# A change to a kernel

A Trainium2 kernel in Tile. Each change is traced through the code before it is run; then its result is given, and at the end why.

## The inputs

From the reference program:

~~~python
kernel_name = 'mk_seq_preln_d2_jaxref_r8_551a5b'
~~~

The reference program's inputs, by name, type and shape:

~~~text
L0_attn_x: float32 [4, 512, 128]
L0_attn_norm_m_w: float32 [128]
L0_attn_in_proj_w: float32 [512, 128]
L0_attn_conv_w: float32 [256, 1, 4]
L0_attn_conv_b: float32 [256]
L0_attn_x_proj_w: float32 [33, 256]
L0_attn_dt_w: float32 [256, 1]
L0_attn_dt_b: float32 [256]
L0_attn_A_log: float32 [256, 16]
L0_attn_D_skip: float32 [256]
L0_attn_out_proj_w: float32 [128, 256]
L0_attn_norm_attn_w: float32 [128]
L0_attn_q_w: float32 [128, 128]
L0_attn_k_w: float32 [64, 128]
L0_attn_v_w: float32 [64, 128]
L0_attn_o_w: float32 [128, 128]
L0_attn_norm_ffn_w: float32 [128]
L0_attn_gate_w: float32 [341, 128]
L0_attn_up_w: float32 [341, 128]
L0_attn_down_w: float32 [128, 341]
L0_ffn_W_fc: float32 [512, 128]
L0_ffn_ln_w: float32 [512]
L0_ffn_ln_b: float32 [512]
L0_ffn_W_proj: float32 [128, 512]
L1_attn_W_in: float32 [128, 512]
L1_attn_conv_w: float32 [4, 1, 256]
L1_attn_conv_b: float32 [256]
L1_attn_W_x: float32 [256, 96]
L1_attn_W_dt: float32 [64, 256]
L1_attn_b_dt: float32 [256]
L1_attn_A_log: float32 [256, 16]
L1_attn_D: float32 [256]
L1_attn_W_out: float32 [256, 128]
L1_ffn_router_w: float32 [128, 8]
L1_ffn_router_b: float32 [8]
L1_ffn_w1: float32 [8, 128, 1024]
L1_ffn_w2: float32 [8, 512, 128]
~~~

## The kernel

This version passes the check below. Parts that the changes do not touch are left out, as marked.

~~~python
import bisect
import math
import re
from contextlib import ExitStack
import concourse.bass as bass
import concourse.tile as tile
from concourse import mybir
from concourse._compat import with_exitstack
F32 = mybir.dt.float32
I32 = mybir.dt.int32
BF16 = mybir.dt.bfloat16
U32 = mybir.dt.uint32
AF = mybir.ActivationFunctionType
ALU = mybir.AluOpType
AX = mybir.AxisListType
PSUM = bass.MemoryType.PSUM
DRAM = bass.MemoryType.DRAM
P = 128
B, T, D = 4, 512, 128
NT = T // P
INNER, NB = 256, 2
NS, KC = 16, 4
DTR1 = 64
HEADS, HD = 4, 32
FFN = 341
FCH = [(0, 128), (128, 128), (256, 85)]
HID, NHC = 512, 4
E, EF = 8, 512
GROUPS = ((0, 1), (2,), (3,))
NR = max(len(g) for g in GROUPS) * NT
NX = NT + E - 1
NG = 2
LATE = 2
SCL, OFF, PROB, NUM = D, D + 1, D + 2, D + 3
XW = D + 4
SCALE = HD ** -0.5
NEG = -1e30
_WIDTHS = [
# ... lines 39 to 47 left out
NV = _at
class Slot:
    def __init__(self, make, ring, bufs):
        self.make, self.ring, self.bufs = make, ring, bufs
        self.real, self.left, self.free, self.placed, self.turn = None, 0, 0.0, False, None
        self.reads, self.writes, self.sums, self.filling = [], [], [], True
class View:
    def __init__(self, slot, shape, box, dims, path=()):
        self.slot, self.shape, self.box, self.dims, self.path = slot, list(shape), box, dims, path
    def to(self, shape, name, *args, **k):
        return View(self.slot, shape, self.box, None, self.path + ((name, args, k),))
# ... lines 59 to 72 left out
    def rearrange(self, pattern, **sizes):
        left, right = (re.findall(r"\(([^)]*)\)|(\S+)", s) for s in pattern.split("->"))
        left, right = ([(a or b).split() for a, b in s] for s in (left, right))
        for names, n in zip(left, self.shape):
            known = math.prod(sizes.get(m, 1) for m in names)
            for m in names:
                sizes.setdefault(m, n // known)
        return self.to([math.prod(sizes[m] for m in names) for names in right], "rearrange", pattern, **sizes)
    def unsqueeze(self, at):
        return self.to(self.shape[:at] + [1] + self.shape[at:], "unsqueeze", at)
    def to_broadcast(self, shape):
        return self.to(shape, "to_broadcast", shape)
    def bitcast(self, dtype):
        return self.to(self.shape, "bitcast", dtype)
    def partition_broadcast(self, n):
        return self.to([n] + self.shape, "partition_broadcast", n)
    def real(self):
        v = self.slot.real
        for name, args, k in self.path:
            v = getattr(v, name)(*args, **k)
        return v
class Op:
    def __init__(self, engine, emit, cost, now):
        self.engine, self.emit, self.cost, self.now = engine, emit, cost, now
        self.deps, self.users, self.slots, self.table, self.bytes = set(), [], [], None, 0
        self.scatter, self.done = None, None
def real(v):
    if isinstance(v, View):
        return v.real()
    if isinstance(v, Op):
        return v.done
    return v
def width(v):
    return math.prod(v.shape[1:])
class Queue:
    def __init__(self, plan, name):
        self.plan, self.name = plan, name
    def __getattr__(self, what):
        return lambda *args, **k: self.plan.call(self.name, what, args, k)
class Plan:
    ENGINES = {
# ... lines 114 to 116 left out
    TABLES = {AF.Exp: "exp", AF.Ln: "exp", AF.Silu: "silu", AF.Gelu: "gelu"}
    SETS = {"exp": "natural_log_exp_and_others", "silu": "silu_and_others", "gelu": "gelu_and_others"}
    SWITCH = 1.35
    SPAN, BUSY = 3.4, 1.3
    def __init__(self, nc, tc):
        self.nc, self.tc, self.ops, self.now, self.made = nc, tc, [], 0.0, {}
        for e in self.ENGINES:
            setattr(self, e, Queue(self, e))
    def tile(self, pool, shape, dtype, tag, name, bufs):
        slot = Slot(lambda: pool.tile(shape, dtype, tag=tag, name=name, bufs=bufs), (pool.name, tag), bufs)
        slot.dtype = dtype
        if tag != "mm":
            slot.turn = self.made[slot.ring] = self.made.get(slot.ring, -1) + 1
        return View(slot, shape, tuple((0, n) for n in shape), list(range(len(shape))))
    def add(self, engine, emit, outs, ins, cost, after=()):
# ... lines 132 to 151 left out
        after = k.pop("after", ())
        out = k["out"] if "out" in k else args[0]
        outs = [v for v in (out, k.get("accum_out")) if isinstance(v, View)]
        rest = [v for v in list(args) + list(k.values()) if isinstance(v, View) and v is not out]
# ... lines 156 to 196 left out
    def order(self):
# ... lines 198 to 200 left out
        for i, op in enumerate(self.ops):
            op.key, op.wait, op.at = (op.now, i), len(op.deps), 0.0
            for d in op.deps:
                d.users.append(op)
# ... lines 205 to 271 left out
    def issue(self):
        table, pool, group = None, None, None
        fixed = {t for e, t in self.ENGINES.items() if e != "gpsimd"}
        with self.tc.manual_schedule(engines=fixed):
            for op in self.order():
                for s in op.slots:
                    if s.real is None:
                        s.real = s.make()
                if op.table and op.table != table:
                    table = op.table
                    self.nc.scalar.preload_act_table_set(self.SETS[table])
                if op.engine != "gpsimd":
                    op.done = op.emit()
                    continue
                if not (op.scatter and pool is not None and pool[-1].scatter == op.scatter):
                    group = pool
                    pool = []
                with ExitStack() as stack:
                    for o in group or ():
                        stack.enter_context(self.tc.issue_after(o.done.ins))
                    op.done = op.emit()
                pool.append(op)
class Net:
    def __init__(self, ctx, tc, a, out):
        self.tc, self.a, self.out = tc, a, out
        self.nc = self.plan = Plan(tc.nc, tc)
        def pool(name, bufs, **k):
            p = ctx.enter_context(tc.tile_pool(name=name, bufs=bufs, **k))
            return lambda shape, dtype, tag, name, bufs=bufs: self.plan.tile(p, shape, dtype, tag, name, bufs)
# ... lines 301 to 311 left out
    def c(self, name, shape, dtype=F32):
        return self.const(shape, dtype, tag=name, name=name)
    def t4(self, name, bufs=2):
        return self.tok([P, NT, D], F32, tag=name, name=name, bufs=bufs)
    def ft(self, name, shape, bufs=2, tag=None):
        return self.feat(shape, F32, tag=tag or name, name=name, bufs=bufs)
    def big(self, name, shape):
        return self.ft(name, shape, tag="big")
    def mm(self, name):
        return self.p_mm([P, T], F32, tag="mm", name=name)
    def mm4(self, name):
        return self.p_mm([P, NT, D], F32, tag="mm", name=name)
    def sm(self, name, shape, bufs=2):
        return self.small(shape, F32, tag=name, name=name, bufs=bufs)
    def vec(self, name):
        at, w = COLS[name]
        return self.vecs[:, at:at + w]
    def load(self, name, shape, view=None):
        t = self.c(f"w_{name}", shape)
        self.nc.sync.dma_start(out=t, in_=self.a[name] if view is None else view)
        return t
    def rows(self, name, chunks):
        w = self.a[name].shape[1]
        return self.load(name, [P, chunks, w], self.a[name].rearrange("(c p) n -> p c n", p=P))
# ... lines 336 to 341 left out
        self.ident = self.c("ident", [P, P])
# ... lines 343 to 377 left out
    def setup_rest(self):
# ... lines 379 to 423 left out
        self.before = self.c("before", [P, P], BF16)
# ... lines 425 to 451 left out
        self.sorted, self.filled = [], []
        for k, rows in enumerate(GROUPS):
            n = len(rows) * NT + E - 1
            d = self.dram([n * P, XW], F32, tag=f"sorted{k}", name=f"sorted{k}", bufs=1)
            for j in range(0, n, NX):
                m = min(NX, n - j)
                self.filled.append(nc.sync.dma_start(
                    out=d[j * P:(j + m) * P, :].rearrange("(j p) d -> p j d", p=P), in_=zero[:, :m, :]
                ))
            self.sorted.append(d)
    def projections(self, layer, win, dtr):
        nc = self.nc
        self.wz.append(self.load(f"z{layer}", [D, INNER], self.a[win][:, INNER:]))
        wx = self.ft("raw_in", [D, INNER], tag="pr", bufs=4)
        nc.sync.dma_start(out=wx, in_=self.a[win][:, :INNER])
        row = self.big("raw_cw", [P, KC, INNER])
        nc.sync.dma_start(
            out=row.rearrange("p k n -> p (k n)"), in_=self.a["cw_rows"][layer].partition_broadcast(P)
        )
        w = self.c(f"taps{layer}", [P, KC, INNER])
        nc.vector.tensor_tensor(w, row, wx.unsqueeze(1).to_broadcast([P, KC, INNER]), ALU.mult)
        self.taps.append(w)
        bc = self.ft("raw_bc", [P, NB, 2 * NS], tag="qT", bufs=1)
# ... lines 475 to 477 left out
        for at in (0, 64, 96):
            nc.gpsimd.tensor_copy(w[:, :, at:at + NS], bc[:, :, 0:NS])
        nc.gpsimd.tensor_copy(w[:, :, 32:32 + NS], bc[:, :, NS:2 * NS])
        self.wbc.append(w)
        down = self.ft("raw_down", [DTR1, INNER], tag="pr", bufs=4)
        up = self.ft("raw_up", [DTR1, INNER], tag="pr", bufs=4)
        nc.sync.dma_start(out=down[:dtr], in_=self.a[f"down{layer}"])
        nc.sync.dma_start(out=up[:dtr], in_=self.a[f"up{layer}"])
        ps = self.mm("step_ps").rearrange("p (c n) -> p c n", c=NB)
        for c in range(NB):
            nc.tensor.matmul(
                ps[:, c, :], lhsT=down[:dtr, c * P:(c + 1) * P], rhs=up[:dtr], start=True, stop=True
            )
        w = self.c(f"step{layer}", [P, NB, INNER])
        nc.scalar.copy(w, ps)
        self.step.append(w)
    def ternary(self, name, raw, shape):
        nc = self.nc
        col = self.c(f"abs_{name}", [P, 1])
        nc.vector.tensor_reduce(
            col, raw, AX.X if len(shape) == 2 else AX.XY, ALU.add, apply_absolute_value=True
        )
        ps = self.mm(f"abs_ps_{name}")
        nc.tensor.matmul(ps[:, 0:1], lhsT=self.ones[:, 0:1].to_broadcast([P, P]), rhs=col, start=True, stop=True)
        thr = self.c(f"thr_{name}", [P, 1])
        nc.vector.tensor_scalar(thr, ps[:, 0:1], 0.5 / (D * HID), 0.5e-6, ALU.mult, ALU.add)
        nthr = self.c(f"nthr_{name}", [P, 1])
        nc.vector.tensor_scalar(nthr, thr, -1.0, None, ALU.mult)
        low = self.big(f"low_{name}", shape)
        nc.vector.tensor_scalar(low, raw, nthr, None, ALU.is_lt)
        w = self.c(f"tern_{name}", shape)
        nc.vector.scalar_tensor_tensor(w, raw, thr, low, ALU.is_gt, ALU.subtract)
        return w
    def load_x(self, b):
        self.rows_x[b] = self.tok([P, NT, XW], F32, tag="x", name=f"x_{b}", bufs=B)
        self.x[b] = self.rows_x[b][:, :, :D]
        self.nc.sync.dma_start(out=self.x[b], in_=self.a["x"][b].rearrange("(t p) d -> p t d", p=P))
    def rstd(self, name, var, eps, r=None):
        nc = self.nc
        r = self.sm("r", [P, NT], bufs=4) if r is None else r
        ve = self.sm("ve", [P, NT], bufs=4)
        nc.gpsimd.tensor_scalar(ve, var, eps, None, ALU.add)
        nc.gpsimd.tensor_tensor(r, ve, self.nhalf, ALU.pow)
        return r
    def moments(self, name, parts):
        nc = self.nc
        mv = self.sm("mv", [P, NT, 2], bufs=4)
        for t, part in enumerate(parts):
            st = self.sm("st", [P, 6], bufs=4)
            nc.vector.bn_stats(st, part)
            nc.vector.bn_aggr(mv[:, t, :], st)
        return mv
    def shifted(self, y, x, mean, r, off=None):
        nc = self.nc
        off = self.sm("nm_r", [P, NT], bufs=4) if off is None else off
        nc.vector.scalar_tensor_tensor(off, mean, -1.0, r, ALU.mult, ALU.mult)
        for t in range(NT):
            nc.scalar.activation(
                y[:, t, :], x[:, t, :], AF.Identity, bias=off[:, t:t + 1], scale=r[:, t:t + 1]
            )
        return y
    def layernorm(self, name, x):
        mv = self.moments(name, [x[:, t, :] for t in range(NT)])
        return self.shifted(self.t4("ln"), x, mv[:, :, 0], self.rstd(name, mv[:, :, 1], 1e-5))
    def two_norms(self, x):
        nc = self.nc
        mv = self.moments("in", [x[:, t, :] for t in range(NT)])
        r = self.rstd("in", mv[:, :, 1], 1e-5)
        ms = self.sm("ms", [P, NT])
        nc.vector.tensor_tensor(ms, r, r, ALU.mult)
        nc.vector.tensor_tensor(ms, ms, mv[:, :, 1], ALU.mult)
        rr = self.rstd("m", ms, 1e-6)
        nc.vector.tensor_tensor(rr, rr, r, ALU.mult)
        y = self.shifted(self.t4("ln"), x, mv[:, :, 0], rr)
        return self.shifted(self.t4("h", bufs=4), x, mv[:, :, 0], r), y
    def rmsnorm(self, name, x):
        nc = self.nc
        ss = self.sm("ss", [P, NT], bufs=4)
        y = self.t4("ln")
        for t in range(NT):
            nc.scalar.activation(y[:, t, :], x[:, t, :], AF.Square, scale=D ** -0.5, accum_out=ss[:, t:t + 1])
        r = self.rstd(name, ss, 1e-6)
        for t in range(NT):
            nc.scalar.activation(y[:, t, :], x[:, t, :], AF.Identity, scale=r[:, t:t + 1])
        return y
    def transposed(self, x, scale=None, to=None):
        nc = self.nc
        ps = self.mm("tp")
        for t in range(NT):
            nc.tensor.transpose(ps[:, t * P:(t + 1) * P], x[:, t, :], self.ident)
        y = self.ft("xT", [P, T]) if to is None else to
        if scale is None:
            nc.scalar.copy(y, ps)
        else:
            nc.scalar.activation(y, ps, AF.Identity, scale=scale)
        return y
    def front(self, b, layer, x, scale=None):
        nc = self.nc
        cb, db = (self.vec(f"{n}{layer}") for n in ("cb", "db"))
        taps, wz, step = self.taps[layer], self.wz[layer], self.step[layer]
        xpad = self.xpad[self.fronts % 2]
        self.fronts += 1
        xT = self.transposed(x, scale, to=xpad[:, KC - 1:])
        yield
        xs = self.ft("xs", [P, NB, T])
        sz = self.ft("sz", [P, NB, T])
        conv, gate, back = [], [], self.backs[self.fronts - 3:self.fronts - 2] if self.fronts > 2 else []
        for c in range(NB):
# ... lines 586 to 591 left out
            conv.append(ps)
            yield
        for c, ps in enumerate(conv):
            nc.scalar.activation(xs[:, c, :], ps, AF.Silu, bias=cb[:, c:c + 1])
        for c in range(NB):
            ps = self.mm("z_ps")
            nc.tensor.matmul(ps, lhsT=wz[:, c * P:(c + 1) * P], rhs=xT, start=True, stop=True)
            gate.append(ps)
        for c, ps in enumerate(gate):
            nc.scalar.activation(sz[:, c, :], ps, AF.Silu)
        yield
        ps = self.mm("bc_ps")
        for c in range(NB):
            nc.tensor.matmul(
                ps, lhsT=self.wbc[layer][:, c, :], rhs=xs[:, c, :], start=(c == 0), stop=(c == NB - 1)
            )
        crow = self.ft("crow", [P, T], tag="f", bufs=2)
        nc.scalar.copy(crow[32:32 + NS, :], ps[32:32 + NS, :])
        cd = self.dram([NS, T], F32, tag="cd", name="cd")
        nc.sync.dma_start(out=cd, in_=crow[32:32 + NS, :])
        parts = self.feat([P, T], BF16, tag="parts", name="parts")
        rest = self.ft("rest", [P, T], tag="f", bufs=2)
        nc.scalar.copy(parts, ps)
        nc.vector.tensor_tensor(rest[64:, :], ps[64:, :], parts[64:, :], ALU.subtract)
        nc.vector.tensor_copy(parts[64:, :], rest[64:, :])
        nc.vector.tensor_tensor(parts[96:, :], rest[96:, :], parts[96:, :], ALU.subtract)
        yield
        delta = self.ft("delta", [P, NB, T])
        du = self.ft("du", [P, NB, T])
        v, e = du, self.ft("sp_e", [P, NB, T], bufs=1)
        for c in range(NB):
            ps = self.mm("dl_ps")
            for i in range(NB):
                nc.tensor.matmul(
                    ps, lhsT=step[:, i, c * P:(c + 1) * P], rhs=xs[:, i, :],
                    start=(i == 0), stop=(i == NB - 1),
                )
            nc.scalar.activation(v[:, c, :], ps, AF.Identity, bias=db[:, c:c + 1])
            nc.scalar.activation(e[:, c, :], ps, AF.Abs, bias=db[:, c:c + 1])
        yield
        nc.scalar.activation(e, e, AF.Exp, scale=-1.0)
        nc.scalar.activation(delta, e, AF.Ln, bias=1.0)
        nc.vector.scalar_tensor_tensor(v, v, 0.0, e, ALU.max, ALU.add)
        nc.gpsimd.tensor_tensor(delta, delta, e, ALU.subtract)
        nc.vector.scalar_tensor_tensor(e, e, -0.5, e, ALU.mult, ALU.mult)
        nc.vector.scalar_tensor_tensor(delta, delta, 0.0, e, ALU.min, ALU.max)
        nc.gpsimd.tensor_tensor(delta, v, delta, ALU.add)
        nc.gpsimd.tensor_tensor(du, delta, xs, ALU.mult)
        yield
        self.m[b] = xs, sz, delta, du, parts, cd
    def scan_states(self, b, layer):
        nc = self.nc
        xs, sz, delta, du, parts, cd = self.m[b]
        skip, neg_a = self.skip[layer], self.neg_a[layer]
        jobs = [(c, n) for c in range(NB) for n in range(0, NS, NG)]
        fed = {}
        added = layer == 0 or b < 2
        def feed(k):
            c, n = jobs[k]
            b_n = []
            for i in range(NG):
                t = self.p_b([P, T], F32, tag="b_n", name="b_n")
                nc.tensor.matmul(
                    t, lhsT=self.sel[:, n + i:n + i + 1].to_broadcast([P, P]), rhs=parts,
                    start=True, stop=True,
                )
                b_n.append(t)
            da = self.decay[k % 3]
            for i in range(NG):
                nc.scalar.activation(
                    da[:, i, 1:], delta[:, c, 1:], AF.Exp,
                    scale=neg_a[:, c * NS + n + i:c * NS + n + i + 1],
                )
            rep = self.scan([P, NG, T], F32, tag="rep", name="rep", bufs=3)
# ... lines 666 to 670 left out
        def drain(k):
            c, n = jobs[k]
            if n == 0:
                y[c] = self.p_y([P, T], F32, tag="y", name="y")
                nc.tensor.matmul(y[c], lhsT=skip[:, c, :], rhs=xs[:, c, :], start=True, stop=False)
            hs = done[k]
            for i in range(1 if added else NG):
                last = n + NG == NS and (added or i == NG - 1)
                nc.tensor.matmul(y[c], lhsT=self.ident, rhs=hs[:, i, :], start=False, stop=last)
            if n + NG == NS:
                nc.vector.tensor_tensor(xs[:, c, :], sz[:, c, :], y[c], ALU.mult)
        y, done = {}, {}
        feed(0)
        for k, (c, n) in enumerate(jobs):
            if k + 1 < len(jobs):
                feed(k + 1)
            b_n, da, rep = fed.pop(k)
            hs = self.scan([P, NG, T], F32, tag="hs", name="hs", bufs=4)
            for i, t in enumerate(b_n):
                nc.vector.tensor_tensor(t, t, du[:, c, :], ALU.mult)
                nc.vector.tensor_tensor_scan(hs[:, i, :], da[:, i, :], t, 0.0, ALU.mult, ALU.add)
            by = nc.vector if b + layer == B and k >= len(jobs) - LATE else nc.gpsimd
            by.tensor_tensor(hs, hs, rep, ALU.mult)
            if added:
                nc.gpsimd.tensor_tensor(hs[:, 0, :], hs[:, 0, :], hs[:, 1, :], ALU.add)
            done[k] = hs
            drain(k)
            yield
    def back(self, b, layer):
        nc = self.nc
        xs = self.m[b][0]
        wout = self.wout0 if layer == 0 else self.wout1
        po = self.mm4("out_ps")
        for t in range(NT):
            for c in range(NB):
                nc.tensor.matmul(
                    po[:, t, :], lhsT=xs[:, c, t * P:(t + 1) * P], rhs=wout[:, c, :],
                    start=(c == 0), stop=(c == NB - 1),
                )
        return po
    def front0(self, b):
        self.h[b], x = self.two_norms(self.x[b])
        yield
        yield from self.front(b, 0, x, self.vec("norm_m"))
    def scan0(self, b):
        yield from self.scan_states(b, 0)
    def back0(self, b):
        h = self.h[b]
        self.backs.append(self.nc.vector.tensor_tensor(h, h, self.back(b, 0), ALU.add))
    def attention(self, b):
        nc = self.nc
        h = self.h[b]
        x = self.rmsnorm("a", h)
        xT = self.transposed(x, self.vec("norm_a"))
        qT = self.ft("qT", [P, T], bufs=1)
        ps = self.mm("q_ps")
        nc.tensor.matmul(ps, lhsT=self.wq, rhs=xT, start=True, stop=True)
        nc.scalar.mul(qT, ps, SCALE)
        kT = self.ft("kT", [P, T], bufs=1)
        ps = self.mm("k_ps")
        nc.tensor.matmul(ps, lhsT=self.wk.rearrange("p h d -> p (h d)"), rhs=xT, start=True, stop=True)
        nc.scalar.copy(kT, ps)
        v = self.v
        ps = self.mm4("v_ps")
        for t in range(NT):
            nc.tensor.matmul(
                ps[:, t, :2 * HD], lhsT=xT[:, t * P:(t + 1) * P], rhs=self.wv, start=True, stop=True
            )
        nc.scalar.copy(v[:, :, :, :HD], ps[:, :, :2 * HD].rearrange("p t (g d) -> p t g d", g=2))
        yield
        o = self.ft("o", [P, NT, D], bufs=1)
        turned = []
        for tiles in ((0, 1), (2,), (3,)):
            for hd in range(HEADS):
                hp, g = slice(hd * HD, (hd + 1) * HD), hd // 2
                at = [0, 1][:len(tiles)]
                ps = self.mm("s_ps")
                pr = self.ft("pr", [P, T], bufs=4)
                nm = self.sm("nm", [P, 2], bufs=4)
                last = turned[-3:-2]
                for n, i in enumerate(tiles):
                    nk, k0 = (i + 1) * P, at[n] * P
                    nc.tensor.matmul(
                        ps[:, k0:k0 + nk], lhsT=qT[hp, i * P:nk], rhs=kT[hp, :nk], start=True, stop=False,
                        after=last,
                    )
                    nc.tensor.matmul(
                        ps[:, k0 + i * P:k0 + nk], lhsT=self.ident_b, rhs=self.causal, start=False, stop=True
                    )
                for n, i in enumerate(tiles):
                    nk, k0 = (i + 1) * P, at[n] * P
                    nc.vector.tensor_reduce(nm[:, n:n + 1], ps[:, k0:k0 + nk], AX.X, ALU.max, negate=True)
                    nc.scalar.activation(pr[:, k0:k0 + nk], ps[:, k0:k0 + nk], AF.Exp, bias=nm[:, n:n + 1])
                blocks = at[-1] + tiles[-1] + 1
                tp = self.mm("tp")
                for j in range(blocks):
                    last = nc.tensor.transpose(tp[:, j * P:(j + 1) * P], pr[:, j * P:(j + 1) * P], self.ident)
                turned.append(last)
                pT = self.ft("pT", [P, T], bufs=4)
                nc.scalar.copy(pT[:, :blocks * P], tp[:, :blocks * P])
                w = HD + 1
                for n, i in enumerate(tiles):
                    for j in range(i + 1):
                        nc.tensor.matmul(
                            tp[:, n * w:(n + 1) * w], lhsT=pT[:, (at[n] + j) * P:(at[n] + j + 1) * P],
                            rhs=v[:, j, g, :], start=(j == 0), stop=(j == i),
                        )
                m = len(tiles)
                po = tp[:, :m * w].rearrange("p (n w) -> p n w", w=w)
                rs = self.sm("rs", [P, 2, 1], bufs=4)
                nc.vector.reciprocal(rs[:, :m, :], po[:, :, HD:])
                nc.vector.tensor_tensor(
                    o[:, tiles[0]:tiles[0] + m, hp], po[:, :, :HD],
                    rs[:, :m, :].to_broadcast([P, m, HD]), ALU.mult,
                )
                yield
        oT = self.transposed(o)
        ps = self.mm4("oproj_ps")
        for t in range(NT):
            nc.tensor.matmul(
                ps[:, t, :], lhsT=oT[:, t * P:(t + 1) * P], rhs=self.wo, start=True, stop=True
            )
        nc.vector.tensor_tensor(h, h, ps, ALU.add)
    def ffn(self, b):
        nc = self.nc
        h = self.h[b]
        xT = self.transposed(self.rmsnorm("f", h), self.vec("norm_f"))
        hT = self.big("hT", [P, len(FCH), T])
        for i, (f0, fn) in enumerate(FCH):
            pg = self.mm("gate_ps")
            nc.tensor.matmul(pg[:fn, :], lhsT=self.wg[:, f0:f0 + fn], rhs=xT, start=True, stop=True)
            pu = self.mm("up_ps")
            nc.tensor.matmul(pu[:fn, :], lhsT=self.wu[:, f0:f0 + fn], rhs=xT, start=True, stop=True)
            sg = self.ft("sg", [P, T], bufs=1)
            nc.scalar.activation(sg[:fn, :], pg[:fn, :], AF.Silu)
            nc.vector.tensor_tensor(hT[:fn, i, :], sg[:fn, :], pu[:fn, :], ALU.mult)
        yield
        ps = self.mm4("down_ps")
        for t in range(NT):
            for i, (f0, fn) in enumerate(FCH):
                nc.tensor.matmul(
                    ps[:, t, :], lhsT=hT[:fn, i, t * P:(t + 1) * P], rhs=self.wd[:fn, i, :],
                    start=(i == 0), stop=(i == len(FCH) - 1),
                )
        nc.vector.tensor_tensor(h, h, ps, ALU.add)
        nc.gpsimd.tensor_tensor(self.x[b], self.x[b], h, ALU.add)
        yield
    def bitffn(self, b):
        nc = self.nc
        xT = self.transposed(self.layernorm("b", self.x[b]))
        g = self.big("gelu", [P, NT, HID])
        for t in range(NT):
            ps = self.mm("fc_ps")
            nc.tensor.matmul(ps, lhsT=xT[:, t * P:(t + 1) * P], rhs=self.wfc, start=True, stop=True)
            nc.scalar.activation(g[:, t, :], ps, AF.Gelu)
        yield
        mv = self.moments("h", [g[:, t, :] for t in range(NT)])
        r = self.rstd("h", mv[:, :, 1], 1e-5)
        self.shifted(g, g, mv[:, :, 0], r)
        gT = self.big("geluT", [P, NHC, T])
        lw, lb = self.vec("lnw"), self.vec("lnb")
        for c in range(NHC):
            tp = self.mm("tp")
            for t in range(NT):
                nc.tensor.transpose(tp[:, t * P:(t + 1) * P], g[:, t, c * P:(c + 1) * P], self.ident)
            nc.scalar.activation(
                gT[:, c, :], tp, AF.Identity, scale=lw[:, c:c + 1], bias=lb[:, c:c + 1]
            )
            yield
        ps = self.mm4("proj_ps")
        for t in range(NT):
            for c in range(NHC):
                nc.tensor.matmul(
                    ps[:, t, :], lhsT=gT[:, c, t * P:(t + 1) * P], rhs=self.wpr[:, c, :],
                    start=(c == 0), stop=(c == NHC - 1),
                )
        nc.vector.tensor_tensor(self.x[b], self.x[b], ps, ALU.add)
    def front1(self, b):
        x = self.layernorm("s", self.x[b])
        yield
        yield from self.front(b, 1, x)
    def scan1(self, b):
        yield from self.scan_states(b, 1)
    def back1(self, b):
        x = self.x[b]
        self.backs.append(self.nc.vector.tensor_tensor(x, x, self.back(b, 1), ALU.add))
    def route(self, b):
        nc = self.nc
        group, n = next((g, g.index(b)) for g in GROUPS if b in g)
        nr, ts = len(group) * NT, slice(n * NT, (n + 1) * NT)
        if n == 0:
            self.choice = (
                self.sm("hot", [P, NR, E], bufs=1)[:, :nr],
                self.small([P, NR, E], BF16, tag="hot_b", name="hot_b", bufs=1)[:, :nr],
            )
        hot, hb = (t[:, ts] for t in self.choice)
        x, row = self.x[b], self.rows_x[b]
        mv = self.moments("e", [x[:, t, :] for t in range(NT)])
        r = self.rstd("e", mv[:, :, 1], 1e-5, row[:, :, SCL])
        ln = self.shifted(self.t4("ln"), x, mv[:, :, 0], r, row[:, :, OFF])
        xT = self.transposed(ln)
        ps = self.mm4("router_ps")
        for t in range(NT):
            nc.tensor.matmul(
                ps[:, t, :E], lhsT=xT[:, t * P:(t + 1) * P], rhs=self.wr, start=True, stop=True
            )
        lg = self.sm("lg", [P, NT, E])
        nc.vector.tensor_tensor(lg, ps[:, :, :E], self.br.unsqueeze(1).to_broadcast([P, NT, E]), ALU.add)
        mx = self.sm("mx", [P, NT])
        nc.vector.tensor_reduce(mx, lg, AX.X, ALU.max)
        mxb = mx.unsqueeze(2).to_broadcast([P, NT, E])
        first = self.sm("first", [P, NT, E])
        nc.vector.tensor_tensor(first, lg, mxb, ALU.is_equal)
        nc.vector.tensor_tensor(first, first, self.index, ALU.mult)
        at = self.sm("at", [P, NT])
        nc.vector.tensor_reduce(at, first, AX.X, ALU.min)
        nc.vector.tensor_tensor(hot, self.index, at.unsqueeze(2).to_broadcast([P, NT, E]), ALU.is_equal)
        self.chosen = nc.vector.tensor_copy(hb, hot)
        nc.vector.tensor_tensor(lg, lg, mxb, ALU.subtract)
        nc.scalar.activation(lg, lg, AF.Exp)
        sum_e = self.sm("sum_e", [P, NT])
        nc.vector.tensor_reduce(sum_e, lg, AX.X, ALU.add)
        nc.vector.reciprocal(row[:, :, PROB], sum_e)
    def sort(self, group):
        nc = self.nc
        hot, hb = self.choice
        nr = len(group) * NT
        rk = self.mm("rank_ps")[:, :nr * E].rearrange("p (t e) -> p t e", e=E)
        nc.tensor.matmul(rk, lhsT=self.before, rhs=hb, start=True, stop=False)
        for s in range(1, nr):
            nc.tensor.matmul(
                rk[:, s:, :], lhsT=self.ones_b.to_broadcast([P, P]), rhs=hb[:, :nr - s, :], start=False, stop=(s == nr - 1)
            )
        ct = self.mm("count_ps")[:, :E]
        for t in range(nr):
            nc.tensor.matmul(ct, lhsT=self.ones_b.to_broadcast([P, P]), rhs=hb[:, t, :], start=(t == 0), stop=(t == nr - 1), after=[self.chosen])
        wide = lambda i, j: self.sm("wide", [P, NR * E], bufs=1)[:, :i * j].rearrange("p (i j) -> p i j", i=i)
        over = wide(E, nr)
        nc.vector.tensor_tensor(
            over, ct.unsqueeze(2).to_broadcast([P, E, nr]), self.steps_k[:, :, :nr], ALU.is_gt
        )
        tiles = self.sm("tiles", [P, E])
        nc.vector.tensor_reduce(tiles, over, AX.X, ALU.add)
        end = self.sm("end", [P, E])
        nc.vector.tensor_tensor_scan(end, self.ones[:, :E], tiles, 0.0, ALU.mult, ALU.add)
        far = self.sm("far", [P, E])
        nc.vector.tensor_tensor(far, end, tiles, ALU.subtract)
        nc.vector.scalar_tensor_tensor(far, far, -1.0, self.index[:, 0, :], ALU.add, ALU.subtract)
        at = wide(nr, E)
        nc.vector.tensor_scalar(at, rk, float(P), None, ALU.is_ge)
        nc.vector.tensor_tensor(at, at, far.unsqueeze(1).to_broadcast([P, nr, E]), ALU.mult)
        nc.vector.tensor_tensor(at, at, self.index[:, 0:1, :].to_broadcast([P, nr, E]), ALU.add)
        nc.vector.scalar_tensor_tensor(at, at, float(P), rk, ALU.mult, ALU.add)
        nc.vector.tensor_tensor(at, at, hot, ALU.mult)
        pos = self.sm("pos", [P, NR], bufs=1)[:, :nr]
        nc.vector.tensor_reduce(pos, at, AX.X, ALU.add)
        posi = self.small([P, NR], I32, tag="pos_i", name="pos_i")[:, :nr]
        nc.vector.tensor_scalar(posi, pos, float(E * P), None, ALU.add)
        past = wide(nr, E)
        nc.vector.tensor_tensor(
            past, end.unsqueeze(1).to_broadcast([P, nr, E]), self.slot[:, :nr, :], ALU.is_le
        )
        own = self.sm("own", [P, NR], bufs=1)[:, :nr]
        nc.vector.tensor_reduce(own, past, AX.X, ALU.add)
        nc.vector.tensor_scalar(own, own, float(E - 1), None, ALU.min)
# ... lines 936 to 944 left out
    def scatter(self, to, index, rows, others, after=(), name="", **k):
        def emit():
            put = self.plan.nc.gpsimd.indirect_dma_start(
                out=real(to), out_offset=bass.IndirectOffsetOnAxis(ap=real(index).bitcast(U32), axis=0),
                in_=real(rows), in_offset=None, **k,
            )
            for other in others:
                if other.done is not None:
                    self.tc.declare_no_dep(put.ins, other.done.ins, reason="every token has a place of its own")
            return put
        op = self.plan.add("gpsimd", emit, [], [index, rows], 1.3, after)
        op.scatter = name
        others.append(op)
    def weights(self, j, own, home="pT", home2="pr"):
        nc = self.nc
        sync = self.plan.nc.sync
        e, after = None, []
# ... lines 962 to 965 left out
        def fetch(part, name, at):
            n = part.shape[1]
            def emit():
                of = self.a[name][bass.ds(e.done, 1) if e else slice(j, j + 1)].rearrange("o p n -> (o p) n")
                return sync.dma_start(out=real(part), in_=of[:, at:at + n])
            nc.add("sync", emit, [part], [], 0.45, after).bytes = 4 * P * n
# ... lines 972 to 982 left out
    def ahead(self):
        self.early = []
        for home in (("sz", "qT"), ("delta", "kT"), ("du", "sg"), ("xs", "f"), ("big", "f"), ("big", "o")):
            self.early.append(self.weights(len(self.early), None, *home))
            yield
    def experts(self, group):
# ... lines 989 to 993 left out
        def fetch(xg, j):
            get = real_nc.sync.dma_start(out=real(xg), in_=real(srt[j * P:(j + 1) * P, :]))
            for put in puts:
                self.tc.add_manual_dep(
                    get.ins, put.done.ins.name,
                    mybir.DependencyInfo(mybir.DependencyClass.Sync, mybir.DependencyReason.DATA),
                )
            return get
# ... lines 1002 to 1015 left out
        def down(j, w, sa, xg):
# ... lines 1017 to 1023 left out
            nc.vector.scalar_tensor_tensor(
                yj, ps[:, :D], xg[:, PROB:PROB + 1], xg[:, :D], ALU.mult, ALU.add
            )
            self.scatter(
                self.flat, xg[:, NUM:], yj, self.stored, name="out", bounds_check=B * T - 1, oob_is_err=False
            )
        ahead, last = load(0), None
        for j in range(nx):
            w, xj, xg = ahead
            pa = self.mm4("a_ps")
            for f in range(EF // P):
                nc.tensor.matmul(
                    pa[:, f, :], lhsT=w[0][:, f * P:(f + 1) * P], rhs=xj, start=True, stop=True
                )
            sa = self.ft("sa", [P, EF // P, P], bufs=2)
            nc.scalar.activation(sa, pa, AF.Silu)
            pg = self.mm4("g_ps")
            for f in range(EF // P):
                nc.tensor.matmul(
                    pg[:, f, :], lhsT=w[1][:, f * P:(f + 1) * P], rhs=xj, start=True, stop=True
                )
            nc.vector.tensor_tensor(sa, sa, pg, ALU.mult)
            if last is not None:
                down(j - 1, *last)
            last = w, sa, xg
            if j + 1 < nx:
                ahead = load(j + 1)
            yield
        down(nx - 1, *last)
    def first(self, b):
        self.back0(b)
        yield from self.attention(b)
    def dense(self, b):
        yield from self.ffn(b)
        yield from self.bitffn(b)
    def second(self, b):
        self.back1(b)
        self.route(b)
        yield
    def run(self):
        self.h, self.m = [None] * B, [None] * B
        self.fronts, self.backs, self.stored = 0, [], []
        self.plan.now = -2.0
        self.setup()
        for _ in self.front0(0):
            pass
        stages = [(0.0, 0.5, self.setup_rest())]
        for b in range(B):
            stages += [(b, 0.9, self.scan0(b)), (B + b, 0.9, self.scan1(b))]
            if b > 0:
                stages.append((b - 0.99, 0.4, self.front0(b)))
            stages.append((b + 1, 0.95, self.first(b)))
            stages.append((b + 2, 0.95, self.dense(b)))
            stages.append((b + 3.01, 0.4, self.front1(b)))
            stages.append((b + B + 1, 0.1, self.second(b)))
        stages.append((2 * B - 0.7, 0.5, self.ahead()))
        for group in GROUPS:
            at = group[-1] + B + 1
            stages.append((at + 0.02, 0.01, self.sort(group)))
            stages.append((at + 0.3, 0.06 * NX, self.experts(group)))
        collect(self.plan, stages)
        self.plan.issue()
def steps(g):
    return {
        "scan0": 16, "scan1": 16, "front0": 8, "front1": 8, "first": 15, "dense": 8, "second": 1,
        "sort": 1, "experts": NX, "setup_rest": 5, "ahead": 6,
    }[g.__name__]
def collect(plan, stages):
    due = [[at, long / steps(g), g] for at, long, g in stages]
    while due:
        s = min(due, key=lambda s: s[0])
        plan.now = s[0]
        s[0] += s[1]
        if next(s[2], s) is s:
            due.remove(s)
@with_exitstack
def tile_net(ctx: ExitStack, tc: tile.TileContext, a, out):
    Net(ctx, tc, a, out).run()
def _layout(i):
# ... lines 1103 to 1105 left out
    def col(v):
        v = v.reshape(-1, P, *v.shape[1:])
        return np.swapaxes(v, 0, 1).reshape(P, -1)
    vecs = {
        "norm_m": col(g[l0 + "norm_m_w"]), "norm_a": col(g[l0 + "norm_attn_w"]),
        "norm_f": col(g[l0 + "norm_ffn_w"]),
        "cb0": col(g[l0 + "conv_b"]), "db0": col(g[l0 + "dt_b"]), "al0": col(g[l0 + "A_log"]),
        "ds0": col(g[l0 + "D_skip"]), "lnw": col(g[f0 + "ln_w"]), "lnb": col(g[f0 + "ln_b"]),
# ... lines 1114 to 1132 left out
def kernel(**inputs):
# ... lines 1134 to 1137 left out
    a = {
        k[3:]: nc.dram_tensor(k, v.shape, mybir.dt.from_np(v.dtype), kind="ExternalInput").ap()
        for k, v in arrays.items()
    }
    out = nc.dram_tensor("out", (B, T, D), F32, kind="ExternalOutput").ap()
# ... lines 1143 to 1147 left out
~~~

## The check

Each version is built for the chip and then run in the instruction-level simulator with its race detector on. The run must end, and the outputs must be finite and agree with the reference within bounds. A version can fail by a data race, a semaphore race, a deadlock, NaN or inf, wrong values, a read of memory that it has not written, or a refusal by the build. The simulator fills memory that was never written with NaN and refuses most reads of bytes that still belong to an earlier tile. Tile gives a tile its slot at its first write; tiles of one tag take their slots in the order in which the code first writes them, while other ready work may be reordered; a deadlock over slots is found when the kernel is built.

## Change 1, to the kernel above

~~~diff
--- before.py
+++ after.py
@@ -512,14 +512,14 @@
         self.rows_x[b] = self.tok([P, NT, XW], F32, tag="x", name=f"x_{b}", bufs=B)
         self.x[b] = self.rows_x[b][:, :, :D]
         self.nc.sync.dma_start(out=self.x[b], in_=self.a["x"][b].rearrange("(t p) d -> p t d", p=P))
-    def rstd(self, name, var, eps, r=None):
+    def rstd(self, var, eps, r=None, scale=1.0):
         nc = self.nc
         r = self.sm("r", [P, NT], bufs=4) if r is None else r
         ve = self.sm("ve", [P, NT], bufs=4)
-        nc.gpsimd.tensor_scalar(ve, var, eps, None, ALU.add)
+        nc.gpsimd.tensor_scalar(ve, var, scale, eps, ALU.mult, ALU.add)
         nc.gpsimd.tensor_tensor(r, ve, self.nhalf, ALU.pow)
         return r
-    def moments(self, name, parts):
+    def moments(self, parts):
         nc = self.nc
         mv = self.sm("mv", [P, NT, 2], bufs=4)
         for t, part in enumerate(parts):
@@ -527,36 +527,42 @@
             nc.vector.bn_stats(st, part)
             nc.vector.bn_aggr(mv[:, t, :], st)
         return mv
-    def shifted(self, y, x, mean, r, off=None):
+    def less(self, mean, scale=-1.0):
+        nm = self.sm("nmean", [P, NT], bufs=4)
+        self.nc.gpsimd.tensor_scalar(nm, mean, scale, None, ALU.mult)
+        return nm
+    def shifted(self, y, x, nmean, r, off=None):
         nc = self.nc
         off = self.sm("nm_r", [P, NT], bufs=4) if off is None else off
-        nc.vector.scalar_tensor_tensor(off, mean, -1.0, r, ALU.mult, ALU.mult)
+        nc.gpsimd.tensor_tensor(off, nmean, r, ALU.mult)
         for t in range(NT):
             nc.scalar.activation(
                 y[:, t, :], x[:, t, :], AF.Identity, bias=off[:, t:t + 1], scale=r[:, t:t + 1]
             )
         return y
-    def layernorm(self, name, x):
-        mv = self.moments(name, [x[:, t, :] for t in range(NT)])
-        return self.shifted(self.t4("ln"), x, mv[:, :, 0], self.rstd(name, mv[:, :, 1], 1e-5))
+    def layernorm(self, x):
+        mv = self.moments([x[:, t, :] for t in range(NT)])
+        nm = self.less(mv[:, :, 0])
+        return self.shifted(self.t4("ln"), x, nm, self.rstd(mv[:, :, 1], 1e-5))
     def two_norms(self, x):
         nc = self.nc
-        mv = self.moments("in", [x[:, t, :] for t in range(NT)])
-        r = self.rstd("in", mv[:, :, 1], 1e-5)
+        mv = self.moments([x[:, t, :] for t in range(NT)])
+        nm = self.less(mv[:, :, 0])
+        r = self.rstd(mv[:, :, 1], 1e-5)
         ms = self.sm("ms", [P, NT])
-        nc.vector.tensor_tensor(ms, r, r, ALU.mult)
-        nc.vector.tensor_tensor(ms, ms, mv[:, :, 1], ALU.mult)
-        rr = self.rstd("m", ms, 1e-6)
-        nc.vector.tensor_tensor(rr, rr, r, ALU.mult)
-        y = self.shifted(self.t4("ln"), x, mv[:, :, 0], rr)
-        return self.shifted(self.t4("h", bufs=4), x, mv[:, :, 0], r), y
-    def rmsnorm(self, name, x):
+        nc.gpsimd.tensor_tensor(ms, r, r, ALU.mult)
+        nc.gpsimd.tensor_tensor(ms, ms, mv[:, :, 1], ALU.mult)
+        rr = self.rstd(ms, 1e-6)
+        nc.gpsimd.tensor_tensor(rr, rr, r, ALU.mult)
+        y = self.shifted(self.t4("ln"), x, nm, rr)
+        return self.shifted(self.t4("h", bufs=4), x, nm, r), y
+    def rmsnorm(self, x):
         nc = self.nc
         ss = self.sm("ss", [P, NT], bufs=4)
         y = self.t4("ln")
         for t in range(NT):
             nc.scalar.activation(y[:, t, :], x[:, t, :], AF.Square, scale=D ** -0.5, accum_out=ss[:, t:t + 1])
-        r = self.rstd(name, ss, 1e-6)
+        r = self.rstd(ss, 1e-6)
         for t in range(NT):
             nc.scalar.activation(y[:, t, :], x[:, t, :], AF.Identity, scale=r[:, t:t + 1])
         return y
@@ -613,7 +619,7 @@
         rest = self.ft("rest", [P, T], tag="f", bufs=2)
         nc.scalar.copy(parts, ps)
         nc.vector.tensor_tensor(rest[64:, :], ps[64:, :], parts[64:, :], ALU.subtract)
-        nc.vector.tensor_copy(parts[64:, :], rest[64:, :])
+        nc.scalar.copy(parts[64:, :], rest[64:, :])
         nc.vector.tensor_tensor(parts[96:, :], rest[96:, :], parts[96:, :], ALU.subtract)
         yield
         delta = self.ft("delta", [P, NB, T])
@@ -626,16 +632,16 @@
                     ps, lhsT=step[:, i, c * P:(c + 1) * P], rhs=xs[:, i, :],
                     start=(i == 0), stop=(i == NB - 1),
                 )
-            nc.scalar.activation(v[:, c, :], ps, AF.Identity, bias=db[:, c:c + 1])
+            nc.scalar.activation(v[:, c, :], ps, AF.Relu, bias=db[:, c:c + 1])
             nc.scalar.activation(e[:, c, :], ps, AF.Abs, bias=db[:, c:c + 1])
         yield
         nc.scalar.activation(e, e, AF.Exp, scale=-1.0)
         nc.scalar.activation(delta, e, AF.Ln, bias=1.0)
-        nc.vector.scalar_tensor_tensor(v, v, 0.0, e, ALU.max, ALU.add)
-        nc.gpsimd.tensor_tensor(delta, delta, e, ALU.subtract)
-        nc.vector.scalar_tensor_tensor(e, e, -0.5, e, ALU.mult, ALU.mult)
-        nc.vector.scalar_tensor_tensor(delta, delta, 0.0, e, ALU.min, ALU.max)
-        nc.gpsimd.tensor_tensor(delta, v, delta, ALU.add)
+        nc.gpsimd.tensor_tensor(v, v, e, ALU.add)
+        nc.gpsimd.tensor_tensor(delta, e, delta, ALU.subtract)
+        nc.scalar.activation(e, e, AF.Square, scale=0.5 ** 0.5)
+        nc.vector.scalar_tensor_tensor(delta, delta, 0.0, e, ALU.max, ALU.min)
+        nc.gpsimd.tensor_tensor(delta, v, delta, ALU.subtract)
         nc.gpsimd.tensor_tensor(du, delta, xs, ALU.mult)
         yield
         self.m[b] = xs, sz, delta, du, parts, cd
@@ -720,7 +726,7 @@
     def attention(self, b):
         nc = self.nc
         h = self.h[b]
-        x = self.rmsnorm("a", h)
+        x = self.rmsnorm(h)
         xT = self.transposed(x, self.vec("norm_a"))
         qT = self.ft("qT", [P, T], bufs=1)
         ps = self.mm("q_ps")
@@ -740,10 +746,12 @@
         yield
         o = self.ft("o", [P, NT, D], bufs=1)
         turned = []
+        w = HD + 1
         for tiles in ((0, 1), (2,), (3,)):
+            at, m = [0, 1][:len(tiles)], len(tiles)
+            weights = []
             for hd in range(HEADS):
-                hp, g = slice(hd * HD, (hd + 1) * HD), hd // 2
-                at = [0, 1][:len(tiles)]
+                hp = slice(hd * HD, (hd + 1) * HD)
                 ps = self.mm("s_ps")
                 pr = self.ft("pr", [P, T], bufs=4)
                 nm = self.sm("nm", [P, 2], bufs=4)
@@ -768,22 +776,26 @@
                 turned.append(last)
                 pT = self.ft("pT", [P, T], bufs=4)
                 nc.scalar.copy(pT[:, :blocks * P], tp[:, :blocks * P])
-                w = HD + 1
-                for n, i in enumerate(tiles):
+                weights.append(pT)
+                if hd < HEADS - 1:
+                    yield
+            for n, i in enumerate(tiles):
+                for hd in range(HEADS):
+                    k = n * HEADS + hd
                     for j in range(i + 1):
                         nc.tensor.matmul(
-                            tp[:, n * w:(n + 1) * w], lhsT=pT[:, (at[n] + j) * P:(at[n] + j + 1) * P],
-                            rhs=v[:, j, g, :], start=(j == 0), stop=(j == i),
+                            tp[:, k * w:(k + 1) * w], lhsT=weights[hd][:, (at[n] + j) * P:(at[n] + j + 1) * P],
+                            rhs=v[:, j, hd // 2, :], start=(j == 0), stop=(j == i),
                         )
-                m = len(tiles)
-                po = tp[:, :m * w].rearrange("p (n w) -> p n w", w=w)
-                rs = self.sm("rs", [P, 2, 1], bufs=4)
-                nc.vector.reciprocal(rs[:, :m, :], po[:, :, HD:])
-                nc.vector.tensor_tensor(
-                    o[:, tiles[0]:tiles[0] + m, hp], po[:, :, :HD],
-                    rs[:, :m, :].to_broadcast([P, m, HD]), ALU.mult,
-                )
-                yield
+            m *= HEADS
+            po = tp[:, :m * w].rearrange("p (n w) -> p n w", w=w)
+            rs = self.sm("rs", [P, 2 * HEADS, 1], bufs=4)[:, :m]
+            nc.vector.reciprocal(rs, po[:, :, HD:])
+            nc.vector.tensor_tensor(
+                o[:, tiles[0]:tiles[-1] + 1, :].rearrange("p t (h d) -> p (t h) d", d=HD), po[:, :, :HD],
+                rs.to_broadcast([P, m, HD]), ALU.mult,
+            )
+            yield
         oT = self.transposed(o)
         ps = self.mm4("oproj_ps")
         for t in range(NT):
@@ -794,7 +806,7 @@
     def ffn(self, b):
         nc = self.nc
         h = self.h[b]
-        xT = self.transposed(self.rmsnorm("f", h), self.vec("norm_f"))
+        xT = self.transposed(self.rmsnorm(h), self.vec("norm_f"))
         hT = self.big("hT", [P, len(FCH), T])
         for i, (f0, fn) in enumerate(FCH):
             pg = self.mm("gate_ps")
@@ -817,17 +829,20 @@
         yield
     def bitffn(self, b):
         nc = self.nc
-        xT = self.transposed(self.layernorm("b", self.x[b]))
+        xT = self.transposed(self.layernorm(self.x[b]))
         g = self.big("gelu", [P, NT, HID])
+        sums = self.sm("ss", [P, NT], bufs=4)
         for t in range(NT):
             ps = self.mm("fc_ps")
             nc.tensor.matmul(ps, lhsT=xT[:, t * P:(t + 1) * P], rhs=self.wfc, start=True, stop=True)
-            nc.scalar.activation(g[:, t, :], ps, AF.Gelu)
-        yield
-        mv = self.moments("h", [g[:, t, :] for t in range(NT)])
-        r = self.rstd("h", mv[:, :, 1], 1e-5)
-        self.shifted(g, g, mv[:, :, 0], r)
+            nc.scalar.activation(g[:, t, :], ps, AF.Gelu, accum_out=sums[:, t:t + 1])
+        yield
         gT = self.big("geluT", [P, NHC, T])
+        nm = self.less(sums, -1.0 / HID)
+        ss = self.sm("ss", [P, NT], bufs=4)
+        for t in range(NT):
+            nc.scalar.activation(gT[:, t, :], g[:, t, :], AF.Square, bias=nm[:, t:t + 1], accum_out=ss[:, t:t + 1])
+        self.shifted(g, g, nm, self.rstd(ss, 1e-5, scale=1.0 / HID))
         lw, lb = self.vec("lnw"), self.vec("lnb")
         for c in range(NHC):
             tp = self.mm("tp")
@@ -846,7 +861,7 @@
                 )
         nc.vector.tensor_tensor(self.x[b], self.x[b], ps, ALU.add)
     def front1(self, b):
-        x = self.layernorm("s", self.x[b])
+        x = self.layernorm(self.x[b])
         yield
         yield from self.front(b, 1, x)
     def scan1(self, b):
@@ -865,9 +880,10 @@
             )
         hot, hb = (t[:, ts] for t in self.choice)
         x, row = self.x[b], self.rows_x[b]
-        mv = self.moments("e", [x[:, t, :] for t in range(NT)])
-        r = self.rstd("e", mv[:, :, 1], 1e-5, row[:, :, SCL])
-        ln = self.shifted(self.t4("ln"), x, mv[:, :, 0], r, row[:, :, OFF])
+        mv = self.moments([x[:, t, :] for t in range(NT)])
+        nm = self.less(mv[:, :, 0])
+        r = self.rstd(mv[:, :, 1], 1e-5, row[:, :, SCL])
+        ln = self.shifted(self.t4("ln"), x, nm, r, row[:, :, OFF])
         xT = self.transposed(ln)
         ps = self.mm4("router_ps")
         for t in range(NT):
~~~

### Trace

1. Hunks in order.
- `rstd`: drops `name`, adds `scale`; the GpSimd `tensor_scalar` becomes mult then add; tags `ve`, `r`.
- `moments`: signature only.
- `less`: new tag `nmean` ([P, 4], 4 slots), written on GpSimd.
- `shifted`: `off` moves from VectorE to GpSimd and takes the negated mean.
- `layernorm`, `two_norms`, `rmsnorm`: new calls; `ms` and `rr` arithmetic moves to GpSimd.
- `front`: the `parts[64:]` copy moves to ScalarE; softplus is rewritten with `Relu` and `Square` (`v`, `e`, `delta`).
- `attention`: four `pT` tiles are held in `weights`; all P·V matmuls go into the last head's `tp`; `rs` grows to [P, 8, 1]; one write to `o` per tile group.
- `ffn`, `front1`: signatures.
- `bitffn`: `Gelu` gains `accum_out`; two `ss` tiles; `gT` is allocated earlier and receives the `Square` output.
- `route`: new calls; `row[:, :, SCL]` and `row[:, :, OFF]` are written by GpSimd.

2. Deciding lines left out: `add`, `call`, `order`, the pool sizes in `__init__`, `weights` and `__getitem__`. They are not guessed at.

3. Are all callers updated? `rstd(mv[:, :, 1], 1e-5, row[:, :, SCL])` binds var, eps, r. `rstd(ss, 1e-5, scale=1.0 / HID)` binds by keyword. All four printed `shifted` sites (five calls) pass `nm`. `off = nmean * r` equals the old `mean * -1 * r`, and with `scale=1.0`, `ve = var + eps`.

4. Are the new GpSimd operands legal? The Trainium skill, "GPSIMD Engine Reference", states that this engine cannot reach PSUM. `mv`, `ms`, `rr`, `nm`, `off`, `sums`, `row`, `v`, `e` and `delta` come from `small`, `tok` or `feat`; none is an `mm` tile. All are F32. The same page warns that consecutive Pool instructions do not order the cores against each other. In the chain `ms`, `ve`, `r`, `rr`, `off` every operand spans partitions 0 to 127 at the same partition index, so of what GpSimd wrote, each core reads only what it wrote itself.

5. Softplus algebra, with z = ps + db, e = exp(-|z|), L = ln(1+e).
- Before: v = max(z,0) + e; delta = v + max(min(L−e, 0), −e²/2).
- After: `Relu` gives max(z,0), and `v + e` matches. `delta = e − L`. `Square` with scale √0.5 gives (√0.5·e)² = e²/2. `(delta max 0) min e` gives min(max(e−L,0), e²/2), the negation of the old clamp. `v − delta` is then the old value.
- At z = 0: e = 1, L = 0.693, e−L = 0.307, clamp 0.5, delta = 1 − 0.307 = 0.693, which is softplus(0).
- `e` is read by two GpSimd instructions before ScalarE squares it in place. The reads stand before the write in code order and name `e` as an operand, so the write-after-read is visible to the dependency tracking.

6. `nc.scalar.copy(parts[64:, :], rest[64:, :])` converts F32 to BF16 from SBUF to SBUF, starting at partition 64 on both sides. The next line computes the residual `rest[96:] − parts[96:]` from whatever rounding was stored, so the three-way split still sums to the original value. `rest[64:]` is written one line above.

7. Activation tables: `Relu` and `Square` are not in `TABLES`, so no switch is planned for them. The Trainium skill, "ScalarE: Activation LUTs", lists relu among the fillers in every set and warns that a missing function gives wrong values silently; it also says the back end places a load before an activation that needs one. `Square` already runs untabled in `rmsnorm` beside the same three sets, and that load pass covers it.

8. Attention PSUM columns, w = 33.
- Tiles (0,1): k = 0..7, columns 0..263 of 512. k = 0..3 use n = 0, i = 0, j = 0, block 0. k = 4..7 use n = 1, j = 0,1, blocks 1 and 2; `blocks` = 1+1+1 = 3, so both were copied into `pT`.
- Tiles (2,): k = 0..3, blocks 0..2, `blocks` = 3.
- Tiles (3,): blocks 0..3, `blocks` = 4, columns 0..131.
No read goes past `pT[:, :blocks * P]`.

9. Do eight groups in one bank clear each other's bits? The Trainium skill, "PSUM — Partial Sum Buffer", says a first matmul clears the written-bits of the whole bank but not the data, and that matmuls complete in program order. In the code each group runs j = 0..i to its stop before the next start, so finished sums survive as data. The hazard is `Plan.order` interleaving groups with disjoint columns: tiles (3,) now has four four-step groups in a bank where there was one. `op.key = (op.now, i)` follows code order, and no `yield` lies between these matmuls. All of them overwrite `tp` columns below 264. Heads 0 to 3 therefore wait on `nc.scalar.copy(pT..., tp[:, :blocks * P])` of head 3, which reads at least 384 columns. The earlier `pT` copies concern earlier heads. `Slot.sums` suggests group tracking as well, but its use is not printed.

10. Layout of `o`: k = n·4 + hd matches `"p t (h d) -> p (t h) d"`. `o` is [P, 4, 128] contiguous, so t steps 128 = 4·32 and the merge is a single step of 32. `po` is [P, m, 33] with m = 8 or 4, `rs[:, :m]` is [P, m, 1], and only those entries are written and read. Each VectorE instruction takes one PSUM input. `m` is reset at the top of every group.

11. Slots of `pT`, `bufs=4`: four tiles are now live together, exactly the count. Can the next group's head 0 deadlock? Its `pT` waits for the previous group's matmuls, which need only the four written `pT`, `v` and head 3's `tp`. Its own `s_ps` and `tp` take other `mm` slots, and its `pr` one of four. `after=last` points backwards, to `turned[-3]`. The other user is `weights(home="pT")` in `experts`, first at 1+4+1+0.3 = 6.3, while `first(3)` spans 4.0 to 4.95, so the two do not overlap. Yields per group are 3 + 1 = 4, as before, so this change gives no reason to alter `steps`.

12. `bitffn`. `sums[:, t]` is written for t = 0..3 before `less` reads it, giving −mean. `Square` with bias −mean accumulates Σ(g−mean)², and `ss/512 + 1e-5` is the biased variance plus eps. `gT` is [P, 4, 512] and `g[:, t, :]` is [P, 512], so the shapes match. The scratch in `gT[:, t]` is overwritten by `gT[:, c, :]` for c = 0..3 before the projection reads it.

13. Tag `big`, 2 slots: `hT`, `g`, `gT` in that order. `gT` needs the slot of `hT`, freed by the down matmuls, which precede `x[b] += h` and thus `g`. `g` and `gT` were already live together. `dense(b)` spans b+2 to b+2.95, so batches do not interleave. Tag `ss`, 4 slots: `sums` and `ss` plus at most one from a concurrent `rmsnorm`, three in all. `nmean` adds 4 small slots and `rs` grows by 24 bytes per tile, too small to sum.

14. Weighing. The algebra, shapes, indices and engine rules close on printed lines. The riskiest new access is the run of accumulation groups in head 3's `tp`; `Slot.sums` likely keeps them sequential. Second is `pT` using all four slots, where no cycle was found. The forecast is a pass, with wrong values or a slot deadlock as the remaining risks.

Verdict before the run: it passes the check (chance of passing: 77 in 100).

### Result

The version passed the check. It also gave the right result on a Trainium2 chip.

## Why change 1 passed

A near version failed with a data race:

~~~text
PsumBankConflict: PSUM bank conflict (core 0): PE WRITE(s_ps_940) and the earlier PE WRITE(s_ps_940) both use PSUM bank 1, partitions 0-31, and nothing orders them: the earlier instruction is PE instruction #182 and engine PE is only synchronized with PE instructions through #173. PSUM collision: two Tensor Engine matmuls from different row tiles (stationary operands at SBUF partitions 0 and 32, tiling mode 32x128) write the same PSUM bank quadrant (partitions 0-127 and 0-127) without ordering. The PE array runs different row tiles of one tiling mode concurrently; on trn2 this is NRT error 1004 (PSUM_COLLISION) at 4 or more fp32 columns per matmul and silently wrong sums at 1-2 columns.
[cut]
~~~

From that version to this one (the hunks that bear on the fault; 2 others are left out):

~~~diff
--- before.py
+++ after.py
@@ -747,15 +747,16 @@
         o = self.ft("o", [P, NT, D], bufs=1)
         turned = []
-        for i in range(NT):
-            nk, w = (i + 1) * P, HD + 1
-            many = HEADS // (1, 2, 4, 4)[i]
+        w = HD + 1
+        for tiles in ((0, 1), (2,), (3,)):
+            at, m = [0, 1][:len(tiles)], len(tiles)
             weights = []
-            for h0 in range(0, HEADS, many):
+            for hd in range(HEADS):
+                hp = slice(hd * HD, (hd + 1) * HD)
                 ps = self.mm("s_ps")
                 pr = self.ft("pr", [P, T], bufs=4)
-                nm = self.sm("nm", [P, HEADS], bufs=4)[:, :many]
+                nm = self.sm("nm", [P, 2], bufs=4)
                 last = turned[-3:-2]
-                for n in range(many):
-                    hp, k0 = slice((h0 + n) * HD, (h0 + n + 1) * HD), n * nk
+                for n, i in enumerate(tiles):
+                    nk, k0 = (i + 1) * P, at[n] * P
                     nc.tensor.matmul(
                         ps[:, k0:k0 + nk], lhsT=qT[hp, i * P:nk], rhs=kT[hp, :nk], start=True, stop=False,
~~~

The most fragile place is the PSUM bank behind `ps = self.mm("s_ps")`. The score matmul takes `lhsT=qT[hp, i * P:nk]` with 32 partitions, so each head is its own row tile, starting at partition 0, 32, 64 or 96. The message states the rule: different row tiles of one tiling mode must not write the same PSUM bank quadrant without ordering.

The near version set `hp` inside `for n in range(many)`. At i = 0, `many` = 4 // 1 = 4, so four heads wrote one `s_ps` tile. The message names `s_ps_940` twice, with stationary operands at partitions 0 and 32, which are heads 0 and 1.

This version, like the kernel before the change, takes a fresh `s_ps` inside `for hd in range(HEADS)` with one `hp`. The tiles (0, 1) that share a bank use the same row tile.

The change puts several heads into one bank only in the last head's `tp`. There `lhsT=weights[hd][:, ...]` and `rhs=v[:, j, hd // 2, :]` span all 128 partitions, so no row tiles arise. The groups use disjoint columns of width 33, at most 8 × 33 = 264 of 512, and the code writes them one after another. The chip run gave the right result.

The trace in hindsight. The forecast was right. Steps 8 and 9 checked the columns and the accumulation groups of the packed `tp`, not the fault of the near version. The row-tile rule was never tested, either on `s_ps` or on the packed `tp`.

Step 9, "Heads 0 to 3 therefore wait on" the copy: the `tp` matmuls are TensorE writes after a read, so this holds. Step 12, 13 and 5 numbers recount.

Step 3 holds: `shifted` is called five times from four functions, `layernorm`, `two_norms` (twice), `bitffn` and `route`, and every call passes `nm`.

Steps 5, 9, 11 and 13 rested on the left-out `add`, `call`, `order` and pool sizes. The pass settles group interleaving and the four live `pT` slots for this build.

To carry over. When a change packs several matmul outputs into one PSUM tile, check the start partition and partition count of each `lhsT`: operands of 32 partitions at different starts are different row tiles and, in one tiling mode, need separate banks, separate bank quadrants or an explicit order. Then check that each accumulation group ends before another group's matmul with `start=True` writes the same bank quadrant.
